# A change to a kernel

A Trainium2 kernel in raw Bass. Each change is traced through the code before it is run; then its result is given, and at the end why.

## The inputs

From the reference program:

~~~python
kernel_name = 'mk_perceiver_d2_seqx_r8_5d47d2'
~~~

The reference program's inputs, by name, type and shape:

~~~text
x: float32 [2, 128, 256]
ctx_2048: float32 [2, 2048, 256]
itok_BxS_0_1023: int32 [2, 128]
L0_xattn_W_kvc: float32 [256, 64]
L0_xattn_W_dq: float32 [256, 96]
L0_xattn_W_uq: float32 [96, 2048]
L0_xattn_W_qr: float32 [96, 1024]
L0_xattn_W_uk: float32 [64, 2048]
L0_xattn_W_kr: float32 [64, 64]
L0_xattn_W_uv: float32 [64, 2048]
L0_xattn_W_o: float32 [2048, 256]
L0_attn_W_in: float32 [1024, 256]
L0_attn_conv_w: float32 [512, 4]
L0_attn_conv_b: float32 [512]
L0_attn_W_x: float32 [160, 512]
L0_attn_W_dt: float32 [512, 128]
L0_attn_b_dt: float32 [512]
L0_attn_A_log: float32 [512, 16]
L0_attn_Dp: float32 [512]
L0_attn_W_out: float32 [256, 512]
L0_ffn_W1: float32 [1024, 256]
L0_ffn_W2: float32 [256, 1024]
L1_xattn_Wq: float32 [256, 256]
L1_xattn_bq: float32 [256]
L1_xattn_Wkv: float32 [256, 512]
L1_xattn_bkv: float32 [512]
L1_xattn_Wp: float32 [256, 256]
L1_xattn_bp: float32 [256]
L1_attn_weight_qkv: float32 [768, 256]
L1_attn_weight_out: float32 [256, 256]
L1_ffn_router_weight: float32 [8, 256]
L1_ffn_sh_gate: float32 [1024, 256]
L1_ffn_sh_up: float32 [1024, 256]
L1_ffn_sh_down: float32 [256, 1024]
L1_ffn_r_gate: float32 [128, 256]
L1_ffn_r_up: float32 [128, 256]
L1_ffn_r_down: float32 [256, 128]
~~~

## The kernel

This version passes the check below. Parts that the changes do not touch are left out, as marked.

~~~python
from contextlib import ExitStack
import concourse.bass as bass
from concourse import mybir
ALU = mybir.AluOpType
ACT = mybir.ActivationFunctionType
AX = mybir.AxisListType
F32 = mybir.dt.float32
BF16 = mybir.dt.bfloat16
F16 = mybir.dt.float16
U8 = mybir.dt.uint8
I32 = mybir.dt.int32
P = 128
B, L, D = 2, 128, 256
T = B * L
CH = D // P
NKEY = 2048
KEYS = B * NKEY
# ... lines 18 to 20 left out
H = 16
HD, KVC, QC, R = 128, 64, 96, 64
LOOKBACK = 8
WIN = LOOKBACK + 1
GQ = P // H
NG = T // GQ
GB = NG // B
GK = GQ * WIN
GK1 = GK + 1
MLA_SCALE = float((HD + R) ** -0.5)
# ... lines 31 to 35 left out
HW = D // H
PAIRS = H // 2
PR = 2 * 3 * HW
CK = 512
CT = CK // P
NC = KEYS // CK
KT = KEYS // P
QMAX = 127.0
# ... lines 44 to 50 stand in the diff
W3 = 2 * (CH * D + D) + CH * 3 * D + CH * D + 2 * CH * (FF + P) + (FT + 1) * D + CH * E
ARENA = 40400
KV_LINKS = 3
# ... lines 54 to 59 stand in the diff
    def __call__(self, ins):
# ... lines 61 to 67 stand in the diff
        def sem(name):
            return ctx.enter_context(nc.semaphore(name))
        def dram(name, shape, dt):
            return nc.dram_tensor(name, shape, dt).ap()
        ps = ctx.enter_context(nc.psum_tensor("ps", [P, 8, 512], F32))
        cst = sb("cst", [P, CST])
        ident, qcos, qsin = cst[:, 0:128], cst[:, 128:256], cst[:, 256:384]
        ones, negdiag, jidx = cst[:, 384:512], cst[:, 512:520], cst[:, 520:529]
# ... lines 76 to 84 left out
        w1 = sb("w1", [P, W1])
        vrow = sb("vrow", [P, PAIRS, KT * 2 * HW], F16)
        arena = sb("arena", [P, ARENA])
        at = [0]
        def phase(start=0):
            at[0] = start
        def take(shape, dt=F32, rows=P):
            n = 1
            for s in shape:
                n *= s
            words = n if dt in (F32, I32) else (n + 1) // 2 if dt in (BF16, F16) else n // 4
            a = arena[0:rows, at[0]:at[0] + words]
            at[0] += words
            assert at[0] <= ARENA, (at[0], ARENA)
            if dt != F32:
                a = a.bitcast(dt)
            if len(shape) > 1:
                names = "abcd"[:len(shape)]
# ... lines 103 to 120 stand in the diff
        w_o = take([H, D])
        w_vo = take([PAIRS, D])
        g_at = at[0]
        grow = take([B, WIN * D])
        r_at = at[0]
        rrow = take([B, WIN * 2 * R])
        gT_at = at[0]
        gT = take([CH, WIN, P])
        krow = take([B, WIN, 2 * KVC])
        kcat = take([B, WIN, P])
        qT = take([NG, H, GQ])
        q_cT = take([T])
        rq = take([2, 2, 2, T])
        rk = take([2, 2, 3, R])
# ... lines 135 to 142 left out
        kid = take([NG, WIN])
        ge = take([NG, WIN])
# ... lines 145 to 148 left out
        mT = take([B * CH])
        phase(g_at)
        pT = take([NG, P])
        phase(r_at)
# ... lines 153 to 162 stand in the diff
            taken[0] += n
            return w1[:, taken[0] - n:taken[0]]
        w_in = part(CH * 2 * DI).rearrange("p (c n) -> p c n", c=CH)
# ... lines 166 to 173 left out
        assert taken[0] == W1
        phase()
# ... lines 176 to 181 left out
        bcT = take([T], rows=2 * DS)
# ... lines 183 to 190 left out
        w2_at = at[0]
        w2 = take([W2])
        cx = take([CT, D])
        cT = take([CH, CK])
        kmx = take([CT * H])
        ksc = take([CT * H])
        krs = take([CT * H])
        vq_at = at[0]
        kb = take([CT, D])
        tq = take([CT * H, HW])
        kq = take([CT * H, HW])
        r1 = take([CT * H, HW])
        k3 = take([CT, H, 3, HW], BF16)
        ktc = take([PAIRS, CK], BF16, rows=PR)
# ... lines 205 to 208 left out
        phase(vq_at)
        vqb = take([CH, KEYS], BF16)
        w_f1 = w2[:, 0:CH * FF].rearrange("p (c n) -> p c n", c=CH)
        w_f2 = w2[:, CH * FF:CH * FF + FT * D].rearrange("p (c n) -> p c n", c=FT)
        phase()
        hq = take([FT, T])
        aT = take([FT, T])
        assert at[0] <= w2_at
        phase()
        kqs = take([2, KEYS + 2 * T], BF16, rows=PR)
# ... lines 219 to 223 left out
        oall = take([PAIRS, 4, HW])
        zall = take([PAIRS, 4])
# ... lines 226 to 231 left out
        tail_at = at[0]
        qz = take([PAIRS, 2, T], BF16, rows=PR)
        sqa = take([PAIRS, 8])
        hmask = take([2], rows=PR)
# ... lines 236 to 240 left out
        phase(tail_at)
        onrm = take([B, D])
        rz = take([PAIRS * 4])
# ... lines 244 to 261 left out
        w3_at = max(at[0], tail_at + 3100)
        phase(w3_at)
# ... lines 264 to 267 left out
        w3a = at[0] - w3_at
# ... lines 269 to 271 left out
        w_su = take([CH, FF + P])
        w_sd = take([FT + 1, D])
        w_rt = take([CH, E])
# ... lines 275 to 294 stand in the diff
        mla_done = sem("mla_done")
        ld_w2 = sem("ld_w2")
        cx_tr = sem("cx_tr")
# ... lines 298 to 314 left out
        st_out = sem("st_out")
        half = sem("half")
        ln_var = sem("ln_var")
# ... lines 318 to 324 stand in the diff
        krs_ready = sem("krs_ready")
        tq_ready = sem("tq_ready")
        k_int = sem("k_int")
# ... lines 328 to 331 left out
        mx_ready = sem("mx_ready")
        mx_scaled = sem("mx_scaled")
        nb_ready = sem("nb_ready")
# ... lines 335 to 353 stand in the diff
        xz_sb = sem("xz_sb")
        aneg_ready = sem("aneg_ready")
        conv = sem("conv")
# ... lines 357 to 385 left out
        te_ready = sem("te_ready")
        moe_gu = sem("moe_gu")
        moe_h = sem("moe_h")
# ... lines 389 to 400 stand in the diff
        xc_ready = sem("xc_ready")
        skip = sem("skip")
        kb_sb = sem("kb_sb")
# ... lines 404 to 416 left out
        kt_scr = dram("kt_scr", (PR, PAIRS, KEYS), BF16)
        kv_scr = dram("kv_scr", (T, WIN, KVC), F32)
        bc_scr = dram("bc_scr", (DS, 2, T), F32)
        def bank(k, at_, n, row=0, rows=P):
            return ps[row:row + rows, k, at_:at_ + n]
        block = ctx.enter_context(nc.Block())
        @block.sync
        def _(sp):
            sp.dma_start(seg_i[:, :], seg_d).then_inc(ld_seg, 16)
            sp.dma_start(xres[:, :, :], x_d).then_inc(ld_x, 16)
# ... lines 427 to 448 stand in the diff
            sp.dma_start(bc_scr.rearrange("s a t -> a s t"), bcT[0:2 * DS, :]).then_inc(st_bc, 16)
            sp.wait_ge(st_bc, 16)
            sp.wait_ge(mla_done, 1)
            sp.dma_start(w2[:, :], w2_d).then_inc(ld_w2, 16)
            with sp.Fori(0, NC) as i:
                key0, states = sp.snap(i * CK), [sp.snap(2 * i + s) for s in range(2)]
                sp.wait_ge(cx_tr, i + 1)
                sp.dma_start(cx[:, :, :], ctx_d[bass.ds(key0, CK), :].rearrange("(p t) d -> p t d", t=CT)).then_inc(ld_cx, 16)
# ... lines 457 to 465 left out
            sp.wait_ge(kt_stored, 16 * NC + 16)
            sp.dma_start(w3[:, 0:w3a], w3_d[:, 0:w3a]).then_inc(ld_w3a, 16)
            sp.dma_start(w3[:, w3a:W3], w3_d[:, w3a:W3]).then_inc(ld_w3b, 16)
# ... lines 469 to 474 left out
            def pair_values(it, kk, n):
                sp.dma_start(sqs[:, kk, :], sqa[:, bass.ds(n, 1), :].rearrange("q o n -> q (o n)")).then_inc(ld_sqs[kk], 16)
                sp.dma_start(vss[:, kk, :], vrow[:, bass.ds(n, 1), :].rearrange("k o n -> k (o n)")).then_inc(ld_vss[kk], 16)
# ... lines 478 to 488 left out
            sp.dma_start(out_d, xres[:, :, :]).then_inc(st_out, 16)
            sp.wait_ge(st_out, 16)
        @block.gpsimd
        def _(pool):
            pool.memset(neghalf[:, :], -0.5).then_inc(half, 1)
            pool.wait_ge(half, 1)
# ... lines 495 to 499 left out
            for b in range(B):
                pool.indirect_dma_start(grow[:, b, :], None, ctx_d, bass.IndirectOffsetOnAxis(ap=idx[:, b:b + 1], axis=0))\
                    .then_inc(got_rows[b], 16)
# ... lines 503 to 508 stand in the diff
                pool.wait_ge(ld_b[s], 16 * i + 16)
                pool.wait_ge(h_ready, 2 * i + s + 1)
                pool.tensor_tensor(dbx[:, s], u[:, :, :], bc[:, s, 0, :].unsqueeze(1).broadcast_to([P, ET, T]), ALU.mult)\
# ... lines 512 to 514 left out
            wide = [P, CT * H, HW]
            def scaled(i):
                pool.wait_ge(krs_ready, i + 1)
                pool.tensor_tensor(tq[:, :, :], kb.rearrange("p t (h d) -> p (t h) d", h=H),
                                   krs.unsqueeze(2).broadcast_to(wide), ALU.mult).then_inc(tq_ready, 1)
            def quantised(i):
                pool.wait_ge(k_int, i + 1)
                pool.tensor_tensor(kq[:, :, :], tq[:, :, :], ksc.unsqueeze(2).broadcast_to(wide), ALU.mult).then_inc(kq_ready, 1)
# ... lines 523 to 525 left out
            with pool.Fori(0, NC - 1) as i:
# ... lines 527 to 530 left out
            quantised(NC - 1)
            root(2)
            root(3)
            pool.wait_ge(pe_step, FF_OUT)
            pool.memset(hmask[0:PR, :], 1.0).then_inc(hmask_set, 1)
            pool.wait_ge(hmask_set, 1)
            pool.affine_select(out=hmask[0:PR, 0:1], in_=hmask[0:PR, 0:1], compare_op=ALU.is_ge, fill=0.0, base=PR // 2 - 1,
                               pattern=[[0, 1]], channel_multiplier=-1).then_inc(hmask_set, 1)
            pool.affine_select(out=hmask[0:PR, 1:2], in_=hmask[0:PR, 1:2], compare_op=ALU.is_ge, fill=0.0, base=-(PR // 2),
# ... lines 540 to 560 left out
        def _(act):
            link = Chain(act, act_chain)
            def columns(k):
                act.wait_ge(ln_tr, k + 1)
# ... lines 565 to 570 stand in the diff
                               bank(n, 0, 512, 0, QC).rearrange("p (h k) -> p h k", h=8), ACT.Copy).then_inc(wabs_sb, 1)
# ... lines 572 to 599 stand in the diff
                    act.activation(krow[:, b, 3 * f:3 * f + 3, 0:KVC],
                                   bank(6 + n % 2, 0, 3 * P).rearrange("p (j k) -> p j k", j=3)[:, :, 0:KVC], ACT.Copy)\
                       .then_inc(kc_sb, 1)
            for n in range(6):
# ... lines 604 to 619 stand in the diff
                               .rearrange("p (g r) -> p g r", g=4), ACT.Copy).then_inc(pt_sb, 1)
            columns(1)
            for m in range(4):
                act.wait_ge(xz, m + 1)
                if m < 2:
                    act.activation(xpad[:, 2 * m:2 * m + 2, :, DC - 1:LP], bank(m, 0, 512)
                                   .rearrange("p (t b l) -> p t b l", t=2, b=B), ACT.Copy).then_inc(xz_sb, 1)
                else:
                    act.activation(zT[:, (m - 2) * 512:(m - 1) * 512], bank(m, 0, 512), ACT.Copy).then_inc(xz_sb, 1)
            act.wait_ge(ld_w1, 16)
            link(act.activation(aneg[:, :, :], a_log, ACT.Exp))
            act.activation(aneg[:, :, :], aneg[:, :, :], ACT.Copy, scale=-1.0).then_inc(aneg_ready, 1)
            act.wait_ge(conv, 1)
            act.activation(th[:, :], acc.rearrange("p t n -> p (t n)"), ACT.Tanh, scale=0.5).then_inc(xc_tanh, 1)
            act.wait_ge(pe_step, DBC)
            act.activation(dtT[:, :], bank(4, 0, T), ACT.Copy).then_inc(dt_sb, 1)
            act.activation(bcT[0:2 * DS, :], bank(4, T, T, 0, 2 * DS), ACT.Copy).then_inc(dt_sb, 1)
            act.wait_ge(dlin_ps, 1)
            link(act.activation(th[:, :], acc.rearrange("p t n -> p (t n)"), ACT.Abs))
            link(act.activation(th[:, :], th[:, :], ACT.Exp, scale=-1.0))
# ... lines 640 to 642 left out
            def decay(i, s):
                act.wait_ge(h_ready, 2 * i + s + 1)
                for t in range(ET):
                    ins = act.activation(dA[:, s, t, :].rearrange("p (b l) -> p b l", b=B)[:, :, 1:L],
                                         delta[:, t, :].rearrange("p (b l) -> p b l", b=B)[:, :, 1:L], ACT.Exp,
                                         scale=aneg[:, t, bass.ds(2 * i + s, 1)])
# ... lines 649 to 652 left out
            def context_columns(i):
                act.wait_ge(cx_tr, i + 2)
                act.wait_ge(v_ps, 2 * i + 2)
                for c in range(CH):
                    act.activation(cT[:, c, :], bank(c, 0, CK), ACT.Copy).then_inc(cT_sb, 1)
# ... lines 658 to 662 left out
            def first_part(i):
                act.wait_ge(kq_ready, i + 2)
                act.wait_ge(ktc_tr, 4 * i + 1)
                act.activation(k3.rearrange("k t h a d -> k (t h) a d")[:, :, 0, :], kq[:, :, :], ACT.Copy).then_inc(k_hi, 1)
            def second_part(i):
                act.wait_ge(r1_ready, i + 1)
                act.activation(k3.rearrange("k t h a d -> k (t h) a d")[:, :, 1, :], r1[:, :, :], ACT.Copy).then_inc(k_hi, 1)
            def key_columns(i):
                for n in (0, 2):
# ... lines 672 to 674 left out
                    act.activation(ktc[:, 2 * n:2 * n + 2, :].rearrange("p a k -> p (a k)"),
                                   bank(4 + n % 2, 0, 512, 0, PR).bitcast(BF16), ACT.Copy).then_inc(ktc_sb[0], 1)
# ... lines 677 to 684 left out
            with act.Fori(0, NC - 1) as i:
# ... lines 686 to 693 left out
            first_part(NC - 1)
            second_part(NC - 1)
            key_columns(NC - 1)
            keys_out(NC - 1)
            act.wait_ge(vsc_ready, 1)
            for m in range(CH):
                act.activation(vT[:, m, :], vT[:, m, :], ACT.Identity, bias=cst[:, 529:530], scale=vrs[:, m:m + 1]).then_inc(v_round, 1)
            act.activation(th[:, :], zT[:, :], ACT.Tanh, scale=0.5).then_inc(z_tanh, 1)
# ... lines 702 to 713 left out
            def probabilities(it, j, half):
# ... lines 715 to 723 left out
                act.activation(out8[:, :, :, :, 0], s_sb[:, j % 2, keys].rearrange("q (n a w) -> q n a w", a=2, w=P), ACT.Exp,
                               bias=nb[:, j % 2:j % 2 + 1], scale=sqs[:, kk, j % 4:j % 4 + 1],
                               accum_out=zs[:, kk, half, j % 4:j % 4 + 1]).then_inc(p_ready, 1)
# ... lines 727 to 740 left out
            for half in range(2):
                probabilities(0, 0, half)
# ... lines 743 to 748 left out
            act.wait_ge(pe_step, ON_TR)
            for c in range(CH):
                act.activation(onT[:, c, :], bank(4, c * T, T), ACT.Copy, scale=vsc[:, c:c + 1]).then_inc(on_cols, 1)
            columns(4)
            act.wait_ge(pe_step, QKV)
            act.activation(q1[:, :], bank(2, 0, D), ACT.Copy, scale=HW ** -0.5).then_inc(q1_sb, 1)
            act.activation(orow[:, 0, :], bank(0, D, D), ACT.Copy).then_inc(oa_rows, 1)
# ... lines 756 to 758 left out
            act.activation(oaT.rearrange("p c t -> p (c t)"), bank(3, 0, 512), ACT.Copy).then_inc(oa_cols, 1)
# ... lines 760 to 762 left out
            for m in range(FT + 1):
# ... lines 764 to 766 left out
                act.activation(tg[:, m % 2, :], bank(m % 4, 0, T), ACT.Tanh, scale=0.5).then_inc(moe_t, 1)
        @block.vector
        def _(dve):
# ... lines 770 to 788 left out
            link(dve.tensor_scalar(base[:, :], segf[:, :], float(-LOOKBACK), float(NKEY - WIN), ALU.add, ALU.min))
            link(dve.tensor_scalar(base[:, :], base[:, :], 0.0, None, ALU.max))
            dve.tensor_copy(idx[:, B:2 * B], base[:, :])
            for b in range(B):
                ins = dve.tensor_scalar(idx[:, b:b + 1], base[:, b:b + 1], float(b * NKEY), None, ALU.add)
# ... lines 794 to 798 left out
            link(dve.tensor_scalar(baseg[:, :], low[:, :], float(NKEY - WIN), 0.0, ALU.min, ALU.max))
            wide = [P, NG, WIN]
            link(dve.tensor_tensor(kid, baseg.unsqueeze(2).broadcast_to(wide), jidx.unsqueeze(1).broadcast_to(wide), ALU.add))
            link(dve.tensor_tensor(ge, kid, low.unsqueeze(2).broadcast_to(wide), ALU.is_ge))
            link(dve.tensor_tensor(kid, kid, segh.unsqueeze(2).broadcast_to(wide), ALU.is_le))
# ... lines 804 to 807 left out
            full = [P, NG, WIN, GQ]
            link(dve.tensor_tensor(mask[:, :, 0:GK].rearrange("p g (j i) -> p g j i", j=WIN),
                                   ge.unsqueeze(3).broadcast_to(full),
                                   negdiag.unsqueeze(1).unsqueeze(1).broadcast_to(full), ALU.add))
            dve.tensor_copy(sc[:, :, GK:GK1], mask[:, :, GK:GK1])
            for p in range(PAIRS):
                dve.wait_ge(qpair, p + 1)
                four = [R, 2, B, L]
                cosb = qcos[R:2 * R, :].unsqueeze(1).unsqueeze(1).broadcast_to(four)
                sinb = qsin[R:2 * R, :].unsqueeze(1).unsqueeze(1).broadcast_to(four)
                r = rq[R:2 * R, p % 2]
                if p >= 2:
                    dve.wait_ge(qr_sb, p - 1)
# ... lines 821 to 830 stand in the diff
                    dve.wait_ge(got_rope[b], 16)
                dve.wait_ge(kc_sb, n + 1)
                if n >= 2:
                    dve.wait_ge(kr_sb, n - 1)
                r = rk[:, n % 2]
                raw = bank(6 + n % 2, 0, 3 * P).rearrange("p (j k) -> p j k", j=3)[:, :, KVC:2 * KVC]
                cs_ = rrow[:, b, :].rearrange("p (j k) -> p j k", j=WIN)[:, 3 * f:3 * f + 3, :]
                dve.tensor_tensor(r[:, 0], raw, cs_[:, :, 0:R], ALU.mult)
                dve.tensor_tensor(r[:, 1, :, 0:R // 2], raw[:, :, R // 2:R], cs_[:, :, R:R + R // 2], ALU.mult)
                ins = dve.tensor_tensor(r[:, 1, :, R // 2:R], raw[:, :, 0:R // 2], cs_[:, :, R + R // 2:2 * R], ALU.mult)
                ins.then_inc(kr_ps, 1)
                dve.wait_ge(kr_ps, n + 1)
                dve.tensor_tensor(krow[:, b, 3 * f:3 * f + 3, KVC:2 * KVC], r[:, 0], r[:, 1], ALU.add).then_inc(kr_sb, 1)
            for n in range(8):
# ... lines 845 to 847 left out
                if n % 4 == 3:
                    b = n // 4
                    s = sc[:, b * GB:(b + 1) * GB, :]
                    dve.wait_ge(sc_ps, n + 1)
# ... lines 852 to 861 stand in the diff
                link(dve.tensor_reduce(m, s, AX.X, ALU.add))
                link(dve.reciprocal(m, m))
                dve.tensor_tensor(s, s, m.unsqueeze(2).broadcast_to([P, GB, GK1]), ALU.mult).then_inc(probs, 1)
            for n in range(4):
                dve.wait_ge(pv0, n + 1)
                dve.tensor_copy(oT.rearrange("k p (g i) -> k g p i", i=GQ)[:, 8 * n:8 * n + 8],
                                bank(4 + n % 2, 0, 512).rearrange("k (g p i) -> k g p i", g=8, p=PAIRS)).then_inc(ot_sb, 1)
            dve.wait_ge(pe_step, MLA_OUT)
# ... lines 870 to 875 left out
            dve.wait_ge(ld_w1, 16)
# ... lines 877 to 895 left out
            dve.wait_ge(pe_step, DLIN)
# ... lines 897 to 912 left out
            def state(i, s):
# ... lines 914 to 920 left out
                dve.tensor_tensor(hc[:, s], hst[:, s, :].rearrange("p (t n) -> p t n", t=ET),
                                  bc[:, s, 1, :].unsqueeze(1).broadcast_to([P, ET, T]), ALU.mult).then_inc(hc_made, 1)
            k3v = k3.rearrange("k t h a d -> k (t h) a d")
            def scale_of(i):
                dve.wait_ge(kq_ready, i + 1)
                for n in range(2):
                    dve.wait_ge(k_ps, 2 * i + n + 1)
                    dve.tensor_tensor(kb[:, 2 * n:2 * n + 2, :], bank(2 + n, 0, 512).rearrange("p (t d) -> p t d", t=2),
                                      b_k.unsqueeze(1).broadcast_to([P, 2, D]), ALU.add).then_inc(kb_sb, 1)
# ... lines 930 to 971 left out
            dve.wait_ge(v_sb, 2 * NC + 2)
# ... lines 973 to 975 left out
            dve.wait_ge(pe_step, Y_DONE)
# ... lines 977 to 986 left out
            dve.wait_ge(pe_step, MIX_OUT)
# ... lines 988 to 997 left out
            dve.wait_ge(pe_step, FF_OUT)
# ... lines 999 to 1001 left out
            dve.wait_ge(pe_step, Q_PS)
# ... lines 1003 to 1016 left out
            dve.wait_ge(pe_step, Q_TR)
# ... lines 1018 to 1067 left out
            dve.wait_ge(o_read, 2 + PAIRS)
            link(dve.reciprocal(rz[:, :], zall.rearrange("q p u -> q (p u)")))
            for b in range(B):
                ins = dve.tensor_tensor(onrm[:, b, :].rearrange("q (p o d) -> q p o d", p=PAIRS, o=2),
                                        oall.rearrange("q p (o b) d -> q b p o d", b=B)[:, b],
                                        rz.rearrange("q (p o b) -> q b p o", o=2, b=B)[:, b].unsqueeze(3)
                                        .broadcast_to([P, PAIRS, 2, HW]), ALU.mult)
            ins.then_inc(on_rows, 1)
            dve.wait_ge(pe_step, X_OUT)
# ... lines 1077 to 1084 left out
            dve.tensor_tensor(s2[:, :, :], s2[:, :, :], m2.unsqueeze(1).broadcast_to([P, 2, H]), ALU.subtract).then_inc(e2_arg, 1)
# ... lines 1086 to 1088 left out
            link(dve.tensor_tensor(e2[:, :, :], e2[:, :, :], z2.unsqueeze(1).broadcast_to([P, 2, H]), ALU.mult))
            for m in range(2):
                ins = dve.tensor_tensor(pv2[:, m, :].rearrange("p (h d) -> p h d", d=HW),
                                        bank(m, D, D).rearrange("p (h d) -> p h d", d=HW),
                                        e2[:, m, :].unsqueeze(2).broadcast_to([P, H, HW]), ALU.mult)
# ... lines 1094 to 1103 left out
            dve.tensor_tensor(te[:, :, :], top[:, :, 0:2], top[:, :, 0:1].broadcast_to([P, B, 2]), ALU.subtract).then_inc(te_arg, 1)
# ... lines 1105 to 1107 left out
            link(dve.tensor_tensor(te[:, :, :], te[:, :, :], tz.unsqueeze(2).broadcast_to([P, B, 2]), ALU.mult))
# ... lines 1109 to 1122 left out
        def _(pe):
            def columns(k):
                pe.wait_ge(ln_rows, 2 * (k + 1))
                for c in range(CH):
                    for b in range(B):
                        mm = pe.transpose(bank(7, c * T + b * L, P), xn[:, b, c * P:(c + 1) * P], ident)
# ... lines 1129 to 1131 left out
            for h in range(H):
                pe.matmul(bank(h // 8, (h % 8) * KVC, KVC, 0, QC), w_uqT[:, h, :], w_ukT[:, h, :], start=True, stop=True)
            for c in range(CH):
# ... lines 1135 to 1183 stand in the diff
                    for j in range(3):
                        for c in range(CH):
                            mm = pe.matmul(bank(6 + n % 2, j * P, P), gT[:, c, 3 * f + j, :], w_kcat[:, c, :],
                                           start=(c == 0), stop=(c == CH - 1))
                    mm.then_inc(kpr, 1)
            for n in range(6):
                b, f = n // 3, n % 3
                pe.wait_ge(kc_sb, n + 1)
                pe.wait_ge(kr_sb, n + 1)
                pe.wait_ge(gt_sb, 10) if n < 2 else pe.wait_ge(kt_sb, n - 1)
# ... lines 1194 to 1205 stand in the diff
                pe.wait_ge(kt_sb, 3 if n < 4 else 6)
                if n >= 2:
                    pe.wait_ge(sc_ps, n - 1)
                for i in range(4):
                    g = 4 * n + i
                    q, b = g * GQ, g // GB
# ... lines 1212 to 1233 stand in the diff
                    mm = pe.transpose(bank(2 + n % 2, i * P, P, 0, GK1), sc[:, 4 * n + i, :], ident)
                mm.then_inc(pt_tr, 1)
# ... lines 1236 to 1242 stand in the diff
                        pr = pT[0:GK1, g, :].rearrange("k (p o i) -> k o p i", o=2, i=GQ)[:, o]
                        mm = pe.matmul(bank(4 + n % 2, i * 64, 64, o * KVC, KVC), kvg[0:GK1, g, :], pr, start=True, stop=True)
                mm.then_inc(pv0, 1)
            pe.wait_ge(ot_sb, 4)
            pe.wait_ge(wvo_sb, 4)
            for b in range(B):
                for p in range(PAIRS):
                    mm = pe.matmul(bank(0, b * D, D), oT[:, p, b * L:(b + 1) * L], w_vo[:, p, :],
                                   start=(p == 0), stop=(p == PAIRS - 1))
            mm.then_inc(pe_step, 1)
            columns(1)
            pe.wait_ge(ld_w1, 16)
# ... lines 1255 to 1273 left out
            for n in range(2):
                pe.matmul(bank(6 + n, 0, 512), ident, acc.rearrange("p t n -> p (t n)")[:, n * 512:(n + 1) * 512],
# ... lines 1276 to 1278 left out
            def state(i, s):
                pe.wait_ge(hc_made, 2 * i + s + 3)
                for n in range(2):
                    mm = pe.matmul(bank(6 + n, 0, 512), ident, hc[:, s].rearrange("p t n -> p (t n)")[:, n * 512:(n + 1) * 512],
# ... lines 1283 to 1288 left out
            def turned(i):
                pe.wait_ge(ld_cx, 16 * i + 16)
                pe.wait_ge(v_sb, 2 * i + 2)
                for t in range(CT):
                    for c in range(CH):
                        mm = pe.transpose(bank(c, t * P, P), cx[:, t, c * P:(c + 1) * P], ident)
                mm.then_inc(cx_tr, 1)
            def keys(i):
                pe.wait_ge(cT_sb, 2 * i + 2)
                pe.wait_ge(kb_sb, 2 * i + 2)
                for t in range(CT):
# ... lines 1300 to 1309 left out
            def key_columns(i, half):
                pe.wait_ge(k3_ready, i + 1)
                for n in (2 * half, 2 * half + 1):
                    pe.wait_ge(ktc_sb[n % 2], 2 * i + n // 2 + 1)
                    for o in range(2):
                        p = 2 * n + o
                        for t in range(CT):
                            dst = bank(4 + n % 2, 0, 512, 0, PR).bitcast(BF16)[:, (o * CT + t) * P:(o * CT + t + 1) * P]
# ... lines 1318 to 1337 left out
            for n in range(8):
# ... lines 1339 to 1342 left out
                else:
                    pe.wait_ge(v_sb, 2 * NC + 2)
# ... lines 1345 to 1349 left out
            pe.wait_ge(kb_sb, 2 * NC + 2)
# ... lines 1351 to 1465 left out
            for c in range(CH):
                for b in range(B):
                    mm = pe.transpose(bank(3, c * T + b * L, P), orow[:, b, c * P:(c + 1) * P], ident)
# ... lines 1469 to 1502 left out
def constants():
    import numpy as np
    half = R // 2
    inv = (1.0 / 10000.0 ** (np.arange(half, dtype=np.float32) / np.float32(half))).astype(np.float32)
    ang = np.arange(NKEY, dtype=np.float32)[:, None] * inv
    cos, sin = np.cos(ang).astype(np.float32), np.sin(ang).astype(np.float32)
    rope = np.concatenate([cos, cos, -sin, sin], 1)
    cst = np.zeros((P, CST), np.float32)
    cst[:, 0:128] = np.eye(P)
    cst[R:, 128:256] = rope[:L, 0:R].T
    cst[R:, 256:384] = rope[:L, R:].T
    cst[:, 384:512] = 1.0
    cst[:, 512:520] = np.where(np.arange(P)[:, None] % GQ == np.arange(GQ), 0.0, NEG)
    cst[:, 520:529] = np.arange(WIN)
    cst[:, 529] = MAGIC
    return cst, rope
def kernel(**inputs):
    import numpy as np
    import concourse.bacc as bacc
    from concourse.bass_utils import run_bass_kernel_spmd
    a = {k: np.asarray(v) for k, v in inputs.items()}
    def rows(w, n=P):
        return w.reshape(-1, n, w.shape[-1]).transpose(1, 0, 2).reshape(n, -1)
    def full(w):
        out = np.zeros((P, w.shape[1]), w.dtype)
        out[:w.shape[0]] = w
# ... lines 1529 to 1550 stand in the diff
        rows(a["L0_attn_W_in"].T), rows(a["L0_attn_W_x"].T), a["L0_attn_W_dt"].T, rows(a["L0_attn_W_out"].T),
        rows(a["L0_attn_conv_w"]), rows(a["L0_attn_conv_b"][:, None]), rows(a["L0_attn_b_dt"][:, None]),
        rows(a["L0_attn_Dp"][:, None]), rows(a["L0_attn_A_log"]), rows(a["L1_xattn_Wkv"]),
        over(a["L1_xattn_bkv"][:D]), rows(a["L1_xattn_bkv"][D:, None]),
    ], 1)
    w2 = np.concatenate([rows(a["L0_ffn_W1"].T), rows(a["L0_ffn_W2"].T)], 1)
    def beside(s, r):
        return np.concatenate([rows(s).reshape(P, CH, -1), rows(r).reshape(P, CH, -1)], 2).reshape(P, -1)
    w3 = np.concatenate([
        rows(a["L1_xattn_Wq"]), over(a["L1_xattn_bq"]), rows(a["L1_xattn_Wp"]), over(a["L1_xattn_bp"]),
        rows(a["L1_attn_weight_qkv"].T), rows(a["L1_attn_weight_out"].T),
        beside(a["L1_ffn_sh_gate"].T, a["L1_ffn_r_gate"].T), beside(a["L1_ffn_sh_up"].T, a["L1_ffn_r_up"].T),
        rows(a["L1_ffn_sh_down"].T), rows(a["L1_ffn_r_down"].T), rows(a["L1_ffn_router_weight"].T),
    ], 1)
    seg = a["itok_BxS_0_1023"].reshape(NG, GQ)
    cst, rope = constants()
    arrays = {
        "x": a["x"].transpose(1, 0, 2),
# ... lines 1569 to 1575 stand in the diff
    args = [nc.dram_tensor(k, v.shape, mybir.dt.from_np(v.dtype), kind="ExternalInput").ap() for k, v in arrays.items()]
    out = nc.dram_tensor("out", (P, B, D), F32, kind="ExternalOutput").ap()
    perceiver_kernel(nc, *args, out)
    r = run_bass_kernel_spmd(nc, [arrays], core_ids=[0])
    return np.asarray(r.results[0]["out"]).transpose(1, 0, 2)
~~~

## The check

Each version is built for the chip and then run in the instruction-level simulator with its race detector on. The run must end, and the outputs must be finite and agree with the reference within bounds. A version can fail by a data race, a semaphore race, a deadlock, NaN or inf, wrong values, a read of memory that it has not written, or a refusal by the build. The simulator fills memory that was never written with NaN and refuses most reads of bytes that still belong to an earlier tile.

## Change 1, to the kernel above

~~~diff
--- before.py
+++ after.py
@@ -44,7 +44,8 @@
 LN255 = 5.541263545158426
 E = 8
 CST = 530
-W0A = CH * QC + H * QC + H * KVC + H * 2 * R + H * R + CH * 2 * R + D + R
+W0A = H * QC + H * KVC + D + R
+W0Q = CH * QC + CH * 2 * R + H * R
 W0B = H * KVC + H * D
 W1 = CH * 2 * DI + ET * (DR + 2 * DS) + DI + ET * D + ET * (DC + 3 + DS) + CH * 2 * D + D + CH
 W2 = CH * FF + FT * D
@@ -54,6 +55,9 @@
 UNITS = B * H
 def unit(it, j):
     return it + j // 8, j % 8
+def adds(c):
+    per = NC // B
+    return c // per * (per - 1) + max(c % per, 1)
 class Chain:
     def __init__(self, engine, semaphore):
         self.engine, self.semaphore, self.n, self.off = engine, semaphore, 0, 0
@@ -61,7 +65,7 @@
         self.n += 1
         ins.then_inc(self.semaphore, 1)
         self.engine.wait_ge(self.semaphore, self.off + self.n)
-def perceiver_kernel(nc, x_d, seg_d, segrep_d, ctx_d, rope_d, cst_d, w0a_d, w0b_d, w1_d, w2_d, w3_d, out_d):
+def perceiver_kernel(nc, x_d, seg_d, segrep_d, ctx_d, rope_d, cst_d, w0a_d, w0q_d, w0b_d, w1_d, w2_d, w3_d, out_d):
     with ExitStack() as ctx:
         def sb(name, shape, dt=F32):
             return ctx.enter_context(nc.sbuf_tensor(name, shape, dt))
@@ -103,18 +107,20 @@
                 a = a.rearrange(f"p ({' '.join(names)}) -> p {' '.join(names)}",
                                 **{k: s for k, s in zip(names[1:], shape[1:])})
             return a
+        early = vrow.rearrange("k p n -> k (p n)").bitcast(F32)
+        csums = early[:, 0:B * CT * D].rearrange("k (b t d) -> k b t d", b=B, t=CT)
+        w0q = early[:, B * CT * D:B * CT * D + W0Q]
+        w_dq = w0q[:, 0:CH * QC].rearrange("p (c n) -> p c n", c=CH)
+        w_kcat = w0q[:, CH * QC:CH * (QC + 2 * R)].rearrange("p (c n) -> p c n", c=CH)
+        w_qr = w0q[:, CH * (QC + 2 * R):W0Q].rearrange("p (h n) -> p h n", h=H)
         phase()
-        w0a = take([W0A])
-        at[0] = 0
-        w_dq = take([CH, QC])
         w_uqT = take([H, QC])
         w_ukT = take([H, KVC])
+        w_kvcT = take([D])
+        w_kr = take([R])
+        w0a = arena[:, 0:W0A]
         w_qall = take([H, 2 * R])
         w_qrs = take([H, R])
-        w_kcat = take([CH, 2 * R])
-        w_kvcT = take([D])
-        w_kr = take([R])
-        assert at[0] == W0A
         w0b = take([W0B])
         at[0] -= W0B
         w_uvT = take([H, KVC])
@@ -153,10 +159,9 @@
         oT = take([PAIRS, T])
         phase(gT_at)
         kvg = take([NG, KVC])
-        phase(CH * QC)
+        phase()
         cs = take([2, CT, D])
-        msum = take([B, D], rows=1)
-        phase(CH * QC)
+        phase()
         kvm = take([NG, KVC], rows=1)
         taken = [0]
         def part(n):
@@ -275,20 +280,22 @@
         assert at[0] == w3_at + W3, (at[0] - w3_at, W3)
         w3 = arena[:, w3_at:w3_at + W3]
         pe_step = sem("pe_step")
-        (WABS, WVO, QLAT, MTR, MLAT, MLA_OUT, DBC, DLIN, Y_DONE, MIX_OUT, FF_OUT, Q_PS, Q_TR, ON_TR, X_OUT,
+        (WABS, QLAT, WVO, MTR, MLAT, MLA_OUT, DBC, DLIN, Y_DONE, MIX_OUT, FF_OUT, Q_PS, Q_TR, ON_TR, X_OUT,
          QKV, OA_TR, SA_OUT, LOGITS) = range(1, 20)
         ld_seg = sem("ld_seg")
         ld_x = sem("ld_x")
         ld_cst = sem("ld_cst")
         ld_segg = sem("ld_segg")
         ld_w0a = sem("ld_w0a")
-        ld_w0b = sem("ld_w0b")
+        ld_w0q = sem("ld_w0q")
         csum = sem("csum")
         ld_cs = [sem(f"ld_cs{k}") for k in range(2)]
-        ld_w1 = sem("ld_w1")
+        got_rope = [sem(f"got_rope{k}") for k in range(2)]
+        ld_w0b = sem("ld_w0b")
         kc_sb = sem("kc_sb")
         st_kv = sem("st_kv")
         ld_kvg = sem("ld_kvg")
+        ld_w1 = sem("ld_w1")
         kvm_ready = sem("kvm_ready")
         dt_sb = sem("dt_sb")
         st_bc = sem("st_bc")
@@ -318,7 +325,8 @@
         ln_rstd = sem("ln_rstd")
         idx_ready = sem("idx_ready")
         got_rows = [sem(f"got_rows{k}") for k in range(2)]
-        got_rope = [sem(f"got_rope{k}") for k in range(2)]
+        rq_ready = sem("rq_ready")
+        qr_sb = sem("qr_sb")
         u_ready = sem("u_ready")
         h_ready = sem("h_ready")
         kq_ready = sem("kq_ready")
@@ -335,19 +343,20 @@
         ln_tr = sem("ln_tr")
         ln_cols = sem("ln_cols")
         identb_ready = sem("identb_ready")
+        wq_made = sem("wq_made")
         wabs_sb = sem("wabs_sb")
-        wvo_sb = sem("wvo_sb")
         qlat_sb = sem("qlat_sb")
-        qpair = sem("qpair")
-        qa_sb = sem("qa_sb")
         kpr = sem("kpr")
         gt_tr = sem("gt_tr")
         gt_sb = sem("gt_sb")
+        qpair = sem("qpair")
+        qa_sb = sem("qa_sb")
         kt_tr = sem("kt_tr")
         kt_sb = sem("kt_sb")
-        mtr_sb = sem("mtr_sb")
+        wvo_sb = sem("wvo_sb")
         sc_ready = sem("sc_ready")
         sc_exp = sem("sc_exp")
+        mtr_sb = sem("mtr_sb")
         pt_tr = sem("pt_tr")
         pt_sb = sem("pt_sb")
         xz = sem("xz")
@@ -389,12 +398,10 @@
         moe_t = sem("moe_t")
         dve_chain = sem("dve_chain")
         ln_rows = sem("ln_rows")
-        qr_sb = sem("qr_sb")
         kr_sb = sem("kr_sb")
         kr_ps = sem("kr_ps")
         scored = sem("scored")
         sc_ps = sem("sc_ps")
-        msum_sb = sem("msum_sb")
         probs = sem("probs")
         pv0 = sem("pv0")
         ot_sb = sem("ot_sb")
@@ -427,22 +434,29 @@
             sp.dma_start(cst[:, :], cst_d).then_inc(ld_cst, 16)
             sp.dma_start(segg_i[:, :], segrep_d).then_inc(ld_segg, 16)
             sp.dma_start(w0a[:, :], w0a_d).then_inc(ld_w0a, 16)
-            sp.dma_start(w0b[:, :], w0b_d).then_inc(ld_w0b, 16)
-            sp.wait_ge(pe_step, WABS)
-            for c in range(NC):
+            sp.dma_start(w0q[:, :], w0q_d).then_inc(ld_w0q, 16)
+            def chunk(c):
                 if c >= 2:
-                    sp.wait_ge(csum, c - 1)
+                    sp.wait_ge(csum, adds(c - 2))
                 sp.dma_start(cs[:, c % 2], ctx_d[c * CK:(c + 1) * CK, :].rearrange("(p t) d -> p t d", t=CT))\
                   .then_inc(ld_cs[c % 2], 16)
-                if c == 1:
-                    sp.dma_start(w1[:, :], w1_d).then_inc(ld_w1, 16)
+            sp.wait_ge(pe_step, WABS)
+            sp.wait_ge(got_rope[1], 16)
+            chunk(0)
+            chunk(1)
+            sp.dma_start(w0b[:, :], w0b_d).then_inc(ld_w0b, 16)
             for b in range(B):
                 sp.wait_ge(kc_sb, 3 * b + 3)
                 sp.dma_start(kv_scr[b * L:(b + 1) * L, :, :], krow[:, b, :, 0:KVC]).then_inc(st_kv, 16)
+                chunk(2 * b + 2)
+                chunk(2 * b + 3)
             sp.wait_ge(st_kv, 32)
             for j in range(WIN):
                 sp.dma_start(kvg[j * GQ:(j + 1) * GQ, :, :], kv_scr[:, j, :].rearrange("(g i) k -> i g k", i=GQ))\
                   .then_inc(ld_kvg, 16)
+            chunk(6)
+            chunk(7)
+            sp.dma_start(w1[:, :], w1_d).then_inc(ld_w1, 16)
             sp.wait_ge(kvm_ready, 1)
             sp.dma_start(kvg[GK:GK1, :, :], kvm[:, :, :]).then_inc(ld_kvg, 16)
             sp.wait_ge(dt_sb, 2)
@@ -503,6 +517,23 @@
             for b in range(B):
                 pool.indirect_dma_start(rrow[:, b, :], None, rope_d, bass.IndirectOffsetOnAxis(ap=idx[:, B + b:B + b + 1], axis=0))\
                     .then_inc(got_rope[b], 16)
+            for b in range(B):
+                pool.wait_ge(got_rows[b], 16)
+                pool.wait_ge(got_rope[b], 16)
+            for p in range(PAIRS):
+                pool.wait_ge(rq_ready, p + 1)
+                r = rq[R:2 * R, p % 2]
+                pool.tensor_tensor(qT[R:2 * R, :, 2 * p:2 * p + 2, :], r[:, 0].rearrange("p o (g i) -> p g o i", i=GQ),
+                                   r[:, 1].rearrange("p o (g i) -> p g o i", i=GQ), ALU.add).then_inc(qr_sb, 1)
+            pool.wait_ge(qr_sb, PAIRS)
+            for c in range(NC):
+                b, k = c * B // NC, c % (NC // B)
+                pool.wait_ge(ld_cs[c % 2], 16 * (c // 2 + 1))
+                if k == 0:
+                    continue
+                if k > 1:
+                    pool.wait_ge(csum, adds(c) - 1)
+                pool.tensor_tensor(csums[:, b], cs[:, 0] if k == 1 else csums[:, b], cs[:, c % 2], ALU.add).then_inc(csum, 1)
             root(1)
             pool.wait_ge(u_ready, 1)
             def input_of(i, s):
@@ -565,6 +596,12 @@
                 act.activation(xnT.rearrange("p c t -> p (c t)"), bank(7, 0, 512), ACT.Copy).then_inc(ln_cols, 1)
             act.wait_ge(ld_cst, 16)
             act.activation(identb[:, :], ident, ACT.Copy).then_inc(identb_ready, 1)
+            act.wait_ge(ld_w0q, 16)
+            act.activation(w_qall[0:QC, :, KVC:2 * KVC], w_qr[0:QC, :, :], ACT.Copy).then_inc(wq_made, 1)
+            half = R // 2
+            for k in range(2):
+                act.activation(w_qrs[0:QC, :, k * half:(k + 1) * half], w_qr[0:QC, :, (1 - k) * half:(2 - k) * half], ACT.Copy)\
+                   .then_inc(wq_made, 1)
             act.wait_ge(pe_step, WABS)
             for n in range(2):
                 act.activation(w_qall[0:QC, 8 * n:8 * n + 8, 0:KVC],
@@ -572,28 +609,27 @@
             act.activation(w_kcat[:, :, KVC:2 * KVC], bank(2, 0, CH * R).rearrange("p (c r) -> p c r", c=CH), ACT.Copy)\
                .then_inc(wabs_sb, 1)
             columns(0)
-            act.wait_ge(pe_step, WVO)
-            for n in range(4):
-                act.activation(w_vo[:, 2 * n:2 * n + 2, :], bank(3 + n, 0, 512).rearrange("p (a n) -> p a n", a=2), ACT.Copy)\
-                   .then_inc(wvo_sb, 1)
             act.wait_ge(pe_step, QLAT)
             act.activation(q_cT[0:QC, :], bank(7, 0, T, 0, QC), ACT.Copy).then_inc(qlat_sb, 1)
+            def window_columns(b, f):
+                if b == 1 and f == 0:
+                    act.wait_ge(kpr, 3)
+                act.wait_ge(gt_tr, 5 * b + f + 1)
+                nj = 2 if f < 4 else 1
+                act.activation(gT.rearrange("p c j q -> p j c q")[:, 2 * f:2 * f + nj],
+                               bank(4 + (5 * b + f) % 2, 0, nj * 2 * P).rearrange("p (j c q) -> p j c q", j=nj, c=CH), ACT.Copy)\
+                   .then_inc(gt_sb, 1)
             for p in range(PAIRS):
                 act.wait_ge(qpair, p + 1)
                 act.activation(qT[0:KVC, :, 2 * p:2 * p + 2, :],
                                bank(p % 2, 0, 512, 0, KVC).rearrange("p (o g i) -> p g o i", o=2, i=GQ),
                                ACT.Copy).then_inc(qa_sb, 1)
-            fill = 0
+                if p >= 3:
+                    window_columns(0, p - 3)
             for b in range(B):
                 if b == 1:
-                    act.wait_ge(kpr, 3)
-                flat = gT.rearrange("p c j q -> p j c q")
-                for f in range(5):
-                    act.wait_ge(gt_tr, fill + 1)
-                    nj = 2 if f < 4 else 1
-                    act.activation(flat[:, 2 * f:2 * f + nj], bank(4 + fill % 2, 0, nj * 2 * P)
-                                   .rearrange("p (j c q) -> p j c q", j=nj, c=CH), ACT.Copy).then_inc(gt_sb, 1)
-                    fill += 1
+                    for f in range(5):
+                        window_columns(1, f)
                 for f in range(3):
                     n = 3 * b + f
                     act.wait_ge(kpr, n + 1)
@@ -604,16 +640,20 @@
                 act.wait_ge(kt_tr, n + 1)
                 act.activation(kcat[:, n // 3, 3 * (n % 3):3 * (n % 3) + 3, :],
                                bank(4 + n % 2, 0, 3 * P).rearrange("p (j k) -> p j k", j=3), ACT.Copy).then_inc(kt_sb, 1)
-            act.wait_ge(pe_step, MTR)
-            act.activation(mT[:, :], bank(6, 8, B * CH), ACT.Copy, scale=1.0 / NKEY).then_inc(mtr_sb, 1)
-            act.wait_ge(pe_step, MLAT)
-            act.activation(kvm.rearrange("p (b g) k -> p b g k", b=B),
-                           bank(6, 64, B * KVC, 0, 1).rearrange("p (b k) -> p b k", b=B).unsqueeze(2)
-                           .broadcast_to([1, B, GB, KVC]), ACT.Copy).then_inc(kvm_ready, 1)
+            act.wait_ge(pe_step, WVO)
+            for n in range(4):
+                act.activation(w_vo[:, 2 * n:2 * n + 2, :], bank(3 + n, 0, 512).rearrange("p (a n) -> p a n", a=2), ACT.Copy)\
+                   .then_inc(wvo_sb, 1)
             for b in range(B):
                 act.wait_ge(sc_ready, b + 1)
                 act.activation(sc[:, b * GB:(b + 1) * GB, :], sc[:, b * GB:(b + 1) * GB, :], ACT.Exp, scale=MLA_SCALE)\
                    .then_inc(sc_exp, 1)
+            act.wait_ge(pe_step, MTR)
+            act.activation(mT[:, :], bank(7, 8, B * CH), ACT.Copy, scale=1.0 / NKEY).then_inc(mtr_sb, 1)
+            act.wait_ge(pe_step, MLAT)
+            act.activation(kvm.rearrange("p (b g) k -> p b g k", b=B),
+                           bank(7, 64, B * KVC, 0, 1).rearrange("p (b k) -> p b k", b=B).unsqueeze(2)
+                           .broadcast_to([1, B, GB, KVC]), ACT.Copy).then_inc(kvm_ready, 1)
             for n in range(8):
                 act.wait_ge(pt_tr, n + 1)
                 act.activation(pT[0:GK1, 4 * n:4 * n + 4, :], bank(2 + n % 2, 0, 512, 0, GK1)
@@ -821,10 +861,8 @@
                 split = "p (o b l) -> p o b l"
                 dve.tensor_tensor(r[:, 0].rearrange("p o (b l) -> p o b l", b=B),
                                   bank(p % 2, 0, 512, R, R).rearrange(split, o=2, b=B), cosb, ALU.mult)
-                link(dve.tensor_tensor(r[:, 1].rearrange("p o (b l) -> p o b l", b=B),
-                                       bank(2 + p % 2, 0, 512, R, R).rearrange(split, o=2, b=B), sinb, ALU.mult))
-                dve.tensor_tensor(qT[R:2 * R, :, 2 * p:2 * p + 2, :], r[:, 0].rearrange("p o (g i) -> p g o i", i=GQ),
-                                  r[:, 1].rearrange("p o (g i) -> p g o i", i=GQ), ALU.add).then_inc(qr_sb, 1)
+                dve.tensor_tensor(r[:, 1].rearrange("p o (b l) -> p o b l", b=B),
+                                  bank(2 + p % 2, 0, 512, R, R).rearrange(split, o=2, b=B), sinb, ALU.mult).then_inc(rq_ready, 1)
             for n in range(6):
                 b, f = n // 3, n % 3
                 if f == 0:
@@ -852,10 +890,6 @@
                     link(dve.tensor_reduce(mx[:, b * GB:(b + 1) * GB], s, AX.X, ALU.max))
                     dve.tensor_tensor(s, s, mx[:, b * GB:(b + 1) * GB].unsqueeze(2).broadcast_to([P, GB, GK1]), ALU.subtract)\
                        .then_inc(sc_ready, 1)
-            for b in range(B):
-                dve.wait_ge(csum, 4 * b + 4)
-                link(dve.tensor_copy(msum[0:1, b, :], bank(6 + b, 0, D, 0, 1)))
-                dve.tensor_tensor(msum[0:1, b, :], bank(6 + b, D, D, 0, 1), msum[0:1, b, :], ALU.add).then_inc(msum_sb, 1)
             for b in range(B):
                 s, m = sc[:, b * GB:(b + 1) * GB, :], mx[:, b * GB:(b + 1) * GB]
                 dve.wait_ge(sc_exp, b + 1)
@@ -1135,49 +1169,44 @@
                 mm = pe.matmul(bank(2, c * R, R), w_kvcT[0:KVC, c * P:(c + 1) * P], w_kr[0:KVC, :], start=True, stop=True)
             mm.then_inc(pe_step, 1)
             columns(0)
-            pe.wait_ge(ld_w0b, 16)
-            for p in range(PAIRS):
-                for o in range(2):
-                    mm = pe.matmul(bank(3 + p // 2, (p % 2) * D, D, o * KVC, KVC), w_uvT[:, 2 * p + o, :], w_o[:, 2 * p + o, :],
-                                   start=True, stop=True)
-            mm.then_inc(pe_step, 1)
+            pe.wait_ge(ld_w0q, 16)
             pe.wait_ge(ln_cols, 1)
             for c in range(CH):
                 mm = pe.matmul(bank(7, 0, T, 0, QC), w_dq[:, c, :], xnT[:, c, :], start=(c == 0), stop=(c == CH - 1))
             mm.then_inc(pe_step, 1)
+            def window_columns(b, f):
+                if f == 0:
+                    pe.wait_ge(got_rows[b], 16)
+                n = 5 * b + f
+                if n >= 2:
+                    pe.wait_ge(gt_sb, n - 1)
+                for j in range(2 * f, min(2 * f + 2, WIN)):
+                    for c in range(CH):
+                        mm = pe.transpose(bank(4 + n % 2, ((j % 2) * CH + c) * P, P), grow[:, b, j * D + c * P:j * D + (c + 1) * P],
+                                          ident)
+                mm.then_inc(gt_tr, 1)
             pe.wait_ge(qlat_sb, 1)
+            pe.wait_ge(wq_made, 3)
             pe.wait_ge(wabs_sb, 3)
             for p in range(PAIRS):
                 if p >= 2:
                     pe.wait_ge(qa_sb, p - 1)
-                    pe.wait_ge(qr_sb, p - 1)
-                else:
-                    pe.wait_ge(wvo_sb, 1)
+                    pe.wait_ge(rq_ready, p - 1)
                 for o in range(2):
                     pe.matmul(bank(p % 2, o * T, T), w_qall[0:QC, 2 * p + o, :], q_cT[0:QC, :], start=True, stop=True)
                 for o in range(2):
                     mm = pe.matmul(bank(2 + p % 2, o * T, T, R, R), w_qrs[0:QC, 2 * p + o, :], q_cT[0:QC, :],
                                    start=True, stop=True)
                 mm.then_inc(qpair, 1)
-            fill = 0
-            for b in range(B):
-                pe.wait_ge(got_rows[b], 16)
-                for n in range(CH * WIN):
-                    if n % 4 == 0:
-                        if fill == 0:
-                            pe.wait_ge(wvo_sb, 4)
-                        if fill >= 2:
-                            pe.wait_ge(gt_sb, fill - 1)
-                    j, c = n // CH, n % CH
-                    mm = pe.transpose(bank(4 + fill % 2, (n % 4) * P, P), grow[:, b, j * D + c * P:j * D + (c + 1) * P], ident)
-                    if n % 4 == 3 or n == CH * WIN - 1:
-                        mm.then_inc(gt_tr, 1)
-                        fill += 1
+                if p >= 3:
+                    window_columns(0, p - 3)
+            for b in range(B):
+                if b == 1:
+                    for f in range(5):
+                        window_columns(1, f)
+                pe.wait_ge(gt_sb, 5 * b + 5)
                 for f in range(3):
-                    pe.wait_ge(gt_sb, fill)
                     n = 3 * b + f
-                    if n == 0:
-                        pe.wait_ge(qlat_sb, 1)
                     if n >= 2:
                         pe.wait_ge(kc_sb, n - 1)
                         pe.wait_ge(kr_ps, n - 1)
@@ -1194,12 +1223,6 @@
                 for j in range(3):
                     mm = pe.transpose(bank(4 + n % 2, j * P, P), krow[:, b, 3 * f + j, :], ident)
                 mm.then_inc(kt_tr, 1)
-            for c in range(NC):
-                pe.wait_ge(ld_cs[c % 2], 16 * (c // 2 + 1))
-                for t in range(CT // 2):
-                    mm = pe.matmul(bank(6 + c // 4, 0, 512, 0, 1), ones[:, 0:1], cs[:, c % 2, 2 * t:2 * t + 2, :],
-                                   start=(c % 4 == 0 and t == 0), stop=(c % 4 == 3 and t == CT // 2 - 1))
-                mm.then_inc(csum, 1)
             pe.wait_ge(qa_sb, PAIRS)
             pe.wait_ge(qr_sb, PAIRS)
             for n in range(8):
@@ -1212,22 +1235,31 @@
                     mm = pe.matmul(bank(n % 2, i * GK, GK), qT[:, g].rearrange("k h i -> k (h i)"), kcat[:, b, :, q % L:q % L + GQ],
                                    start=True, stop=True)
                 mm.then_inc(scored, 1)
-            pe.wait_ge(msum_sb, B)
+            pe.wait_ge(ld_w0b, 16)
+            pe.wait_ge(kt_sb, 6)
+            pe.wait_ge(kr_ps, 6)
+            for p in range(PAIRS):
+                for o in range(2):
+                    mm = pe.matmul(bank(3 + p // 2, (p % 2) * D, D, o * KVC, KVC), w_uvT[:, 2 * p + o, :], w_o[:, 2 * p + o, :],
+                                   start=True, stop=True)
+            mm.then_inc(pe_step, 1)
+            pe.wait_ge(csum, adds(NC - 1))
             for b in range(B):
                 for c in range(CH):
-                    mm = pe.matmul(bank(6, 8 + CH * b + c, 1), msum[0:1, b, c * P:(c + 1) * P], ones[0:1, 0:1],
-                                   start=True, stop=True)
+                    for t in range(CT):
+                        mm = pe.matmul(bank(7, 8 + CH * b + c, 1), csums[:, b, t, c * P:(c + 1) * P], ones[:, 0:1],
+                                       start=(t == 0), stop=(t == CT - 1))
             mm.then_inc(pe_step, 1)
             pe.wait_ge(mtr_sb, 1)
             for b in range(B):
                 for c in range(CH):
-                    mm = pe.matmul(bank(6, 64 + KVC * b, KVC, 0, 1), mT[:, CH * b + c:CH * b + c + 1], w_kcat[:, c, 0:KVC],
+                    mm = pe.matmul(bank(7, 64 + KVC * b, KVC, 0, 1), mT[:, CH * b + c:CH * b + c + 1], w_kcat[:, c, 0:KVC],
                                    start=(c == 0), stop=(c == CH - 1))
             mm.then_inc(pe_step, 1)
             for n in range(8):
                 pe.wait_ge(probs, 1 if n < 4 else 2)
                 if n < 2:
-                    pe.wait_ge(qr_sb, PAIRS)
+                    pe.wait_ge(wvo_sb, 4)
                 else:
                     pe.wait_ge(pt_sb, n - 1)
                 for i in range(4):
@@ -1236,7 +1268,8 @@
             pe.wait_ge(ld_kvg, 16 * (WIN + 1))
             for n in range(4):
                 pe.wait_ge(pt_sb, 2 * n + 2)
-                pe.wait_ge(kt_sb, 6) if n < 2 else pe.wait_ge(ot_sb, n - 1)
+                if n >= 2:
+                    pe.wait_ge(ot_sb, n - 1)
                 for i in range(8):
                     g = 8 * n + i
                     for o in range(2):
@@ -1529,22 +1562,21 @@
         return out
     def over(v):
         return np.broadcast_to(v, (P, v.shape[-1]))
-    def swap(w):
-        return np.concatenate([w[..., R // 2:], w[..., :R // 2]], -1)
     uq = a["L0_xattn_W_uq"].reshape(QC, H, HD)
     uk = a["L0_xattn_W_uk"].reshape(KVC, H, HD)
     uv = a["L0_xattn_W_uv"].reshape(KVC, H, HD)
     qr = a["L0_xattn_W_qr"].reshape(QC, H, R)
     kvc = rows(a["L0_xattn_W_kvc"]).reshape(P, CH, KVC)
     w0a = np.concatenate([
-        rows(a["L0_xattn_W_dq"]),
         uq.transpose(2, 1, 0).reshape(P, -1),
         uk.transpose(2, 1, 0).reshape(P, -1),
-        full(np.concatenate([np.zeros_like(qr), qr], 2).reshape(QC, -1)),
-        full(swap(qr).reshape(QC, -1)),
-        np.concatenate([kvc, np.zeros_like(kvc)], 2).reshape(P, -1),
         full(a["L0_xattn_W_kvc"].T),
         full(a["L0_xattn_W_kr"]),
+    ], 1)
+    w0q = np.concatenate([
+        rows(a["L0_xattn_W_dq"]),
+        np.concatenate([kvc, np.zeros_like(kvc)], 2).reshape(P, -1),
+        full(qr.reshape(QC, -1)),
     ], 1)
     w0b = np.concatenate([uv.transpose(2, 1, 0).reshape(P, -1), rows(a["L0_xattn_W_o"])], 1)
     w1 = np.concatenate([
@@ -1569,7 +1601,7 @@
         "seg": a["itok_BxS_0_1023"].T,
         "segg": np.broadcast_to(seg.T[None], (H, GQ, NG)).reshape(P, NG),
         "context": a["ctx_2048"].reshape(KEYS, D),
-        "rope": rope, "cst": cst, "w0a": w0a, "w0b": w0b, "w1": w1, "w2": w2, "w3": w3,
+        "rope": rope, "cst": cst, "w0a": w0a, "w0q": w0q, "w0b": w0b, "w1": w1, "w2": w2, "w3": w3,
     }
     arrays = {f"in_{k}": np.ascontiguousarray(v) for k, v in arrays.items()}
     nc = bacc.Bacc("TRN2", target_bir_lowering=False, num_devices=1)
~~~

### Trace

**Step 1. The hunks in order.**
- Constants: `W0A` is redefined, `W0Q` is new. `adds(c)` gives csum thresholds. `w0q_d` is a new argument.
- Layout: `csums` and `w0q` (`w_dq`, `w_kcat`, `w_qr`) are f32 views of `vrow`. The arena head is repacked, and `cs` and `kvm` move to offset 0. `msum` goes.
- Semaphores: `QLAT` and `WVO` are renumbered. `ld_w0q`, `rq_ready` and `wq_made` are added, `msum_sb` is removed.
- SP: `chunk(c)` loads are spread between the other DMAs; `w0b` and `w1` are issued later.
- Pool: takes the rope adds (`qr_sb`) and the context sums (`csum`).
- ACT: builds `w_qall` and `w_qrs`. `window_columns` is interleaved with the pairs; the `w_vo` copies and the mean steps move later, and the mean steps move to bank 7.
- DVE: the rope add and the msum code are removed.
- PE: WVO (banks 3 to 6) comes after scoring, the csum matmuls are replaced by matmuls over `csums` into bank 7, and windows are interleaved.
- Host: `w0a` is repacked, `w0q` is new, `swap` is dropped.

**Step 2. Sizes.** W0A = 1536+1024+256+64 = 2880, equal to `w_uqT, w_ukT, w_kvcT, w_kr` taken from 0. Then `w_qall` is 2880..4928, `w_qrs` 4928..5952, `w0b` 5952..11072, `w_vo` 11072..13120. The old head was 6400 words, so everything after shrinks by 448. `vrow` holds 8·1024 f16 = 4096 f32 words. `csums` takes 2·4·256 = 2048 and `W0Q` = 192+256+1024 = 1472, total 3520. It fits.

**Step 3. Does the host packing match the views?** `w0q` is dq (192), kvc with zeros (256), qr (1024), and the views cut at 192, 448 and 1472. `w0a` is uq, uk, kvc.T, kr, in take order. The dict order `w0a, w0q, w0b` matches the parameters. `w_qall[.., KVC:2*KVC]` gets qr, as the old zero-padded concat gave. `w_qrs` for k=0 gets columns 32..64 into 0..32, for k=1 the reverse, which is the old `swap`. ACT binds `half` locally, but `for half in range(2)` already made it local there, and Pool still sees the semaphore.

**Step 4. First reads of the new weights.** ACT does `act.wait_ge(ld_w0q, 16)` before reading `w_qr`, and its later write into `w_kcat[:, :, KVC:2*KVC]` therefore follows the DMA. PE waits `ld_w0q`, then `wq_made` 3 and `wabs_sb` 3 before the pair matmuls. All three writers are covered.

**Step 5. Does `cs` overwrite live weights?** `cs` is 0..2048, over `w_uqT` and part of `w_ukT`. Both are read only before WABS. SP has `sp.wait_ge(pe_step, WABS)` before `chunk(0)`, and matmuls complete in program order.

**Step 6. csum by hand.** NC = 8, per = 4. adds(0..7) = 1,1,2,3,4,4,5,6.
- Pool c=0: waits ld_cs[0]≥16, no add. c=1: waits ld_cs[1]≥16, adds cs0+cs1, csum 1.
- c=2: ld_cs[0]≥32, csum≥1, then 2. c=3: ld_cs[1]≥32, csum≥2, then 3.
- c=4: ld_cs[0]≥48. c=5: ld_cs[1]≥48, fresh sum for b=1, csum 4.
- c=6 waits csum≥4 and gives 5; c=7 waits 5 and gives 6.

Overwrites: chunk 2 and 3 wait 1 (add 1 read both halves), chunk 4 waits 2, chunk 5 waits 3, chunk 6 and 7 wait 4. Each previous occupant has been read. Each `ld_cs[k]` has one DMA in flight at a time, so no intermediate count can deceive. The in-place adds are separated by the csum waits, which covers the rule that Pool cores are not ordered by program order.

**Step 7. Rope handover.** DVE writes `r[:, 0]`, then `r[:, 1]` with `rq_ready`. Is the first write covered by the second's increment? The Trainium skill's TensorE page describes the DVE queue as strict FIFO, and its VectorE page has the next op start only after the pipe drains. The unchanged `kr_ps` code relies on the same thing across three ops. Pool waits `rq_ready` p+1. DVE reuse waits `qr_sb` p-1, so for p=2 it needs the pair-0 add finished. The operands are SBUF, 64 partitions, three free dims; no PSUM touches Pool.

**Step 8. PSUM for pairs and windows.** Pairs use banks 0/1 and 2/3. For p=0 and p=1, wabs_sb 3 clears banks 0 to 2, and bank 3 is unused. For p≥2, `qa_sb` p-1 and `rq_ready` p-1 cover both readers of bank p%2 and the reader of bank 2+p%2. Windows use 4/5. n=0,1 are first uses; n=2 waits gt_sb 1; n=5 waits gt_sb 4, the count of the n=3 reader. The slot `((j % 2)*CH + c)` equals the old n%4. For b=1, ACT waits kpr 3 before rewriting gT.

**Step 9. kpr and key transposes.** kpr uses banks 6/7. Bank 7 held QLAT, whose read is covered by `qlat_sb` before the pairs. Bank 6 has no earlier user now that WVO moved. Transposes n<2 wait gt_sb 10.

**Step 10. The moved WVO.** Bank 3's rope reader: qr_sb 8 implies rq_ready 8. Banks 4/5: kt_sb 6. Bank 6: kc_sb 6 was waited for, plus `kr_ps` 6. Probability transposes on banks 2/3 wait `wvo_sb` 4 for n<2. PV on 4/5 dropped its kt_sb wait, but that same wvo_sb 4 stands earlier on PE.

**Step 11. Mean path.** MTR writes bank 7 columns 8..11, after kc_sb 6 and kr_ps 6 released kpr n=5, and after csum 6. Each group runs t=0..3 to its end before the next start, so `start` clearing the bank's bits loses no open sum. All 2048 keys of a batch enter: 4 chunks × 4 t × 128 partitions, scale 1/NKEY. MLAT waits mtr_sb. ACT writes `kvm` at 0..2048 over `cs`, after MLAT, hence after csum 6: no reader or DMA is left. `columns(1)` reuses bank 7 after ld_kvg 160, which follows kvm_ready.

**Step 12. Could it deadlock?** SP at b=0 waits kc_sb 3, then csum 1. csum needs Pool past qr_sb 8, which needs DVE and PE pairs only. At b=1 kc_sb 6 needs windows and kpr, none needing a chunk beyond 0 and 1 or `w0b`. Chunks 6 and 7 come before `kvm_ready`. ACT waits WVO before the exponentials; PE's WVO needs scoring, which needs only DVE's `sc_ps`. In the pairs, PE p=5 waits gt_sb 1, and ACT supplies it after qpair 4. `pe_step` order WABS, QLAT, WVO, MTR, MLAT matches PE's program order. No cycle appears.

**Step 13. Late moves.** kvg overlays gT: st_kv 32 follows kc_sb 6, so all gT reads are over. `w1` is a separate tensor and its users wait `ld_w1`. The later writers of `vrow` are in left-out lines; PE reads `csums` and `w_kcat` before MLA_OUT, and the value work comes after `mla_done`.

**Step 14. Weighing.** No count, bank or overlay is left open. The riskiest new access is Pool's reading of `cs` against SP's refill, closed by `sp.wait_ge(csum, adds(c - 2))`. Next is the unseen reuse of `vrow`, where the printed order points to safety. The forecast is that the version passes.

Verdict before the run: it passes the check (chance of passing: 88 in 100).

### Result

The version passed the check.

## Why change 1 passed

A near version failed with a data race:

~~~text
RaceCondition: Serialization hazard (Pool instruction with Q7 core 4 reading SBUF partitions 64-79 then Pool instruction with Q7 core 0 reading SBUF partitions 64-79): the earlier instruction completes at semaphore $150 >= 16 and engine Pool has only waited for $150 >= 0 when the current instruction issues; two Q7 cores both reading, or both writing, the same 16 SBUF partitions at the same time can corrupt data and hang the Pool engine (seen on trn2 hardware). Make the Pool engine wait for the earlier instruction's completion before it issues the current one.
Earlier instruction:
[cut]
~~~

From that version to this one:

~~~diff
--- before.py
+++ after.py
@@ -518,4 +518,7 @@
                 pool.indirect_dma_start(rrow[:, b, :], None, rope_d, bass.IndirectOffsetOnAxis(ap=idx[:, B + b:B + b + 1], axis=0))\
                     .then_inc(got_rope[b], 16)
+            for b in range(B):
+                pool.wait_ge(got_rows[b], 16)
+                pool.wait_ge(got_rope[b], 16)
             for p in range(PAIRS):
                 pool.wait_ge(rq_ready, p + 1)
@@ -523,4 +526,5 @@
                 pool.tensor_tensor(qT[R:2 * R, :, 2 * p:2 * p + 2, :], r[:, 0].rearrange("p o (g i) -> p g o i", i=GQ),
                                    r[:, 1].rearrange("p o (g i) -> p g o i", i=GQ), ALU.add).then_inc(qr_sb, 1)
+            pool.wait_ge(qr_sb, PAIRS)
             for c in range(NC):
                 b, k = c * B // NC, c % (NC // B)
~~~

The easiest place to break was Pool's new rope add. Its operands start at `R`, partition 64: `r = rq[R:2 * R, p % 2]`. Q7 cores are counted from the operand's start partition, so core 0 reads partitions 64-79 there. In an earlier Pool instruction that starts at partition 0, core 4 reads those partitions.

The near version went from the indirect DMAs to the rope adds with no Pool wait on the DMAs' completion. Its message names core 4, then core 0, on partitions 64-79. The earlier instruction completes at `$150 >= 16`, and Pool had waited only for `>= 0`. On Pool in this kernel an increment of 16 is a DMA's, so the earlier instruction is likely one of the gathers that take `idx`. The message does not show which one.

`pool.wait_ge(got_rows[b], 16)` and `pool.wait_ge(got_rope[b], 16)` make all four gathers complete first. The opposite crossing, from rope adds starting at 64 to context sums starting at 0, is closed by `pool.wait_ge(qr_sb, PAIRS)`. Its failure alone was not run.

The deciding rule, no two Q7 cores both reading, or both writing, the same 16 partitions at once, comes from the message. The code supplies the start partitions.

On a chip. No chip run of this version is shown, and a pass in the simulator leaves that open.

The trace in hindsight. The forecast was right, but no step decided the real risk. Step 7 noted "64 partitions" and never asked which Q7 core reads them. Step 12 used qr_sb 8 only for deadlock, and the got_rows and got_rope waits on Pool were never traced.

Step 12 is false in "which needs DVE and PE pairs only". Before its rope adds Pool waits for its own four gathers, and PE's pairs wait for ACT's `qa_sb` and, from p=3, for `got_rows[0]` inside `window_columns`. It is false too in "which needs only DVE's `sc_ps`": scoring also waits for `qa_sb`, `qr_sb` and `kt_sb`, and WVO for `ld_w0b`. None of these waits closes a cycle.

Step 7 is also false in "the next op start only after the pipe drains". The VectorE page adds that "A next op that is not held starts earlier".

Step 14 is false in "The riskiest new access is Pool's reading of `cs`". The near run failed at a change of start partition between Pool instructions.

The sizes, the csum thresholds and the bank waits recount correctly. Step 13 rested partly on left-out lines for the reuse of `vrow`; the pass settles that doubt for the simulator.

To carry over. When work moved to Pool starts at a different partition from its neighbours on that queue, indirect DMAs included, work out which Q7 core touches each 16 partitions. Then look for a Pool wait on the earlier instruction's completion at each change of start.
